# A change to a kernel

A Trainium2 kernel in raw Bass. Each change is traced through the code before it is run; then its result is given, and at the end why.

## The inputs

From the reference program:

~~~python
kernel_name = 'mk_gnn_resnorm_d4_gnn_r8_5d72dd'
~~~

The reference program's inputs, by name, type and shape:

~~~text
x: float32 [6250, 128]
src: int32 [106250]
dst: int32 [106250]
edge_attr_32: float32 [106250, 32]
edge_type_8: int32 [106250]
L0_gnn_coeffs_t: float32 [3]
L0_gnn_lin_weight: float32 [3, 128, 128]
L0_gnn_lin_bias: float32 [3, 128]
L0_gnn_att_src: float32 [3, 1, 4, 32]
L0_gnn_att_dst: float32 [3, 1, 4, 32]
L1_gnn_W1: float32 [160, 256]
L1_gnn_b1: float32 [256]
L1_gnn_g1: float32 [256]
L1_gnn_be1: float32 [256]
L1_gnn_W2: float32 [256, 128]
L1_gnn_b2: float32 [128]
L1_gnn_Wu: float32 [256, 128]
L1_gnn_bu: float32 [128]
L1_gnn_gu: float32 [128]
L1_gnn_beu: float32 [128]
L2_gnn_W: float32 [8, 128, 128]
L2_gnn_bias_term: float32 [8, 128]
L2_gnn_gate_weight: float32 [8, 128, 1]
L2_gnn_gate_bias: float32 [8, 1]
L2_gnn_loop_weight: float32 [128, 128]
L3_gnn_W: float32 [128, 128]
L3_gnn_att_src: float32 [1, 4, 32]
L3_gnn_att_dst: float32 [1, 4, 32]
L3_gnn_bias: float32 [128]
L3_gnn_gamma: float32 [128]
L3_gnn_beta: float32 [128]
~~~

## The kernel

This version passes the check below. Parts that the changes do not touch are left out, as marked.

~~~python
import concourse.bass as bass
from concourse import mybir
import numpy as np
from collections import namedtuple
from contextlib import ExitStack, contextmanager
F32 = mybir.dt.float32
I32 = mybir.dt.int32
ALU = mybir.AluOpType
ACT = mybir.ActivationFunctionType
AX = mybir.AxisListType
MAX_OVER_PARTITIONS = bass.bass_isa.ReduceOp.max
P = 128
F = 128
H = 4
C = F // H
HID = 2 * F
ED = 32
R = 8
T = 8
STACK = P // 32
GE = T * P
HOT_ON_ACT = 3
RING = 4
ONE, AS = F, F + 1
TAB = AS + 2 * H
SUMS = AS + H
EPS = 1e-5
SOFTMAX_EPS = 1e-16
SLOPE = 0.2
SPREAD = 20.0
BIG = 3.0e38
Shapes = namedtuple("Shapes", "N E NT NP NW NG NB NBATCH BN")
Step = namedtuple("Step", "n slot visit group col base")
def shapes_of(n, e):
    nb = 7
    nbatch = n // (P * nb) + 1
    nbatch += 1 - nbatch % 2
    nt = nbatch * nb
    ng = -(-e // (GE * RING)) * RING
    return Shapes(n, e, nt, nt * P, nt * P + P, ng, nb, nbatch, nb * P)
def wait(eng, sem, value):
    if isinstance(value, int) and value <= 0:
        return
    eng.wait_ge(sem, value)
# ... lines 45 to 51 left out
    def at(n, k, visit):
        for stage, lags in stages:
            steps = []
            for lag in lags:
                inside = not isinstance(n, int) or 0 <= n - lag < sh.NG
                steps.append(Step(n - lag, (k - lag) % RING, visit + (k - lag) // RING, n - lag, n - lag, None) if inside else None)
            if any(st is not None for st in steps):
                stage(*steps)
# ... lines 60 to 68 left out
def uses_before(i, k):
    return (i - k) // 2
def uses_of(sh, k):
    return (sh.NBATCH + 1 - k) // 2
def sweep(eng, sh, stages):
    def at(n, parity):
        for fn, lag in stages:
            if not isinstance(n, int) or 0 <= n - lag < sh.NBATCH:
                fn(n - lag, (parity - lag) % 2)
# ... lines 78 to 86 left out
class Net:
    def __init__(self, nc, ctx, sh, ins, out):
        self.nc, self.ctx, self.sh, self.ins, self.out = nc, ctx, sh, ins, out
        self.phases = 0
        def sb(name, shape, dt=F32):
            return ctx.enter_context(nc.sbuf_tensor(name, shape, dt))
        self.x = sb("x_nodes", [P, sh.NT, F])
        self.acc = sb("acc_t", [P, 2, sh.NW])
# ... lines 95 to 110 left out
        def dram(name, shape, dt=F32):
            return nc.dram_tensor(name, shape, dt, kind="Internal").ap()
# ... lines 113 to 118 left out
def phase(net, names, rings=()):
    nc = net.nc
    net.phases += 1
    tag = f"_{net.phases}"
    sems = {n: nc.alloc_semaphore(n + tag) for n in names}
    for n in rings:
        sems[n] = [nc.alloc_semaphore(f"{n}{i}{tag}") for i in range(RING)]
    handles = []
    for s in sems.values():
        handles += s if isinstance(s, list) else [s]
    with ExitStack() as ctx:
        def sb(name, shape, dt=F32):
            return ctx.enter_context(nc.sbuf_tensor(name + tag, shape, dt))
        def ps(name, shape):
            return ctx.enter_context(nc.psum_tensor(name + tag, shape, F32))
        scope = namedtuple("Scope", ["sb", "ps", "block"] + list(sems))
        with nc.Block() as block:
            yield scope(sb, ps, block, **sems)
    nc.clear_and_free_semaphores(handles)
    nc.all_engine_barrier()
def tiled(ap, n, width):
    return ap.unsqueeze(2).broadcast_to([P, n, width])
def over_tiles(ap, n, width):
    return ap.unsqueeze(1).broadcast_to([P, n, width])
def one_tile(buf, t):
    return buf[:, bass.ds(t, 1), :].rearrange("p t f -> p (t f)")
def moments(nc, sh, six, buf, i):
    for t in range(sh.NB):
        nc.vector.bn_stats(one_tile(six, i * sh.NB + t), one_tile(buf, i * sh.NB + t))
# ... lines 148 to 168 left out
    dve.drain()
    dve.scalar_tensor_tensor(shift, mean2, -0.5, scale, ALU.mult, ALU.mult)
    dve.drain().then_inc(s.factors, 1)
def root(nc, s, n, scale, work):
    nc.scalar.wait_ge(s.variance, n)
    nc.scalar.activation(scale, work[:, 2, :], ACT.Sqrt).then_inc(s.rooted, 1)
    nc.scalar.wait_ge(s.factors, n)
def normalise_on_act(nc, sh, out, buf, scale, shift, i):
    for t in range(sh.NB):
        tile = i * sh.NB + t
        last = nc.scalar.activation(one_tile(out, tile), one_tile(buf, tile), ACT.Identity,
                                    scale=scale[:, bass.ds(tile, 1)], bias=shift[:, bass.ds(tile, 1)])
    return last
def normalise_on_dve(nc, sh, out, buf, scale, shift, i):
    for t in range(sh.NB):
        tile = i * sh.NB + t
        last = nc.vector.tensor_scalar(one_tile(out, tile), one_tile(buf, tile), scale[:, bass.ds(tile, 1)],
                                       shift[:, bass.ds(tile, 1)], ALU.mult, ALU.add)
    return last
def prepare(net):
    nc, sh, a = net.nc, net.sh, net.ins
    names = ["loaded", "x_in", "combined", "turned", "turned_copied", "folded", "folded_copied",
             "checked", "check_copied", "check_turned", "index_in", "index_done", "index_out",
             "flag_max", "flag_row"]
    with phase(net, names) as s:
        lw = s.sb("lin_w", [P, 3, F])
        mix = s.sb("mix", [P, 3])
        wo = s.sb("w_out_in", [P, 2, F])
        wi = s.sb("w_in_out", [P, F])
        att = s.sb("att_cols", [P, 2, 3])
        att3 = s.sb("att3_cols", [P, 2])
        acol = s.sb("acol", [P, 2, 2])
        heads = s.sb("heads", [P, H])
        fold = s.sb("fold", [P, 2, 2 * H])
        bcols = s.sb("bias_cols", [P, 3])
        bcol = s.sb("bias_col", [P, 1])
        brow3 = s.sb("bias_rows", [1, 3, F])
        row = s.sb("row", [1, 2, TAB])
        tmp = s.sb("tmp", [P, 3])
        dst_i = s.sb("dst_i", [P, sh.NG, T], I32)
        src_i = s.sb("src_i", [P, sh.NG, T], I32)
        typ_i = s.sb("typ_i", [P, sh.NG, T], I32)
        rel = s.sb("rel", [P, sh.NG, T])
        base_row = s.sb("base_row", [1, sh.NG])
        worst = s.sb("worst", [P, 2])
        worst_all = s.sb("worst_all", [P, 1])
        slow_i = s.sb("slow_i", [P, sh.NT], I32)
        pt = s.ps("pt", [P, 2, P])
        pf = s.ps("pf", [P, 512])
        pr = s.ps("pr", [P, 512])
        pb = s.ps("pb", [P, 512])
        LOADS = 19
        @s.block.sync
        def _(sp):
            loads = [
                (lw[:, :, :], a["L0_gnn_lin_weight"].rearrange("b o i -> o b i")),
                (mix[:, :], a["L0_gnn_coeffs_t"].partition_broadcast(P)),
                (wi[:, :], a["L3_gnn_W"]),
                (att[:, 0, :], a["L0_gnn_att_src"].rearrange("b q h c -> (q h c) b")),
                (att[:, 1, :], a["L0_gnn_att_dst"].rearrange("b q h c -> (q h c) b")),
# ... lines 229 to 244 left out
            with nc.allow_non_contiguous_dma(reason="small weights, once"):
                for to, of in loads:
                    sp.dma_start(to, of).then_inc(s.loaded, 16)
                sp.dma_start(net.x[:, :, :], a["x"].rearrange("(t p) f -> p t f", p=P)).then_inc(s.x_in, 16)
                sp.wait_ge(s.index_done, 1)
                sp.dma_start(net.rel_index, src_i[:, :, :]).then_inc(s.index_out, 16)
            sp.wait_ge(s.index_out, 16)
            sp.wait_ge(s.x_in, 16)
        @s.block.vector
        def _(dve):
            dve.wait_ge(s.loaded, 16 * LOADS)
            def mixed(out, parts):
                nc.vector.tensor_scalar(out, parts[0], mix[0:out.shape[0], 0:1], None, ALU.mult)
                for b in (1, 2):
                    dve.drain()
                    nc.vector.scalar_tensor_tensor(out, parts[b], mix[0:out.shape[0], b:b + 1], out, ALU.mult, ALU.add)
                dve.drain()
# ... lines 262 to 312 left out
        def _(pool):
            pool.wait_ge(s.flag_max, 1)
            nc.gpsimd.partition_all_reduce(worst_all[:, :], worst[:, 0:1], P, MAX_OVER_PARTITIONS).then_inc(s.flag_row, 1)
        @s.block.tensor
        def _(pe):
            pe.wait_ge(s.combined, 1)
            nc.tensor.transpose(pt[:, 0, :], wo[:, 0, :], net.ident[:, :])
            nc.tensor.transpose(pt[:, 1, :], wi[:, :], net.ident[:, :]).then_inc(s.turned, 1)
            pe.wait_ge(s.turned_copied, 1)
            nc.tensor.matmul(pf[:, 0:2 * H], wo[:, 0, :], fold[:, 0, :], start=True, stop=True)
            nc.tensor.matmul(pf[:, 16:16 + 2 * H], wo[:, 1, :], fold[:, 1, :], start=True, stop=True)
            nc.tensor.matmul(pf[0:1, 64:64 + 2 * H], bcol[:, :], fold[:, 0, :], start=True, stop=True).then_inc(s.folded, 1)
            pe.wait_ge(s.checked, 1)
            nc.tensor.matmul(pr[:, 0:2 * TAB], net.ones_row[:, :], row[:, :, :].rearrange("p l c -> p (l c)"), start=True, stop=True)
            nc.tensor.matmul(pb[:, 0:sh.NG], net.ones_row[:, :], base_row[:, :], start=True, stop=True).then_inc(s.check_copied, 1)
def halves(sh):
    return [slice(0, 4), slice(4, sh.NB)]
def turn_nodes(net, s, xb, xt, px):
    nc, sh = net.nc, net.sh
    def stage(i, k):
        wait(nc.gpsimd, s.x_turned, i - 1)
        nc.gpsimd.sem_inc(s.pool_passed, 1)
        nc.gpsimd.tensor_copy(xb[:, k, :, :], net.x[:, bass.ds(i * sh.NB, sh.NB), :]).then_inc(s.x_staged, 1)
    def turn(i, k):
        nc.tensor.wait_ge(s.x_staged, i + 1)
        wait(nc.tensor, s.xt_ready, i - 1)
        for t in range(sh.NB):
            last = nc.tensor.transpose(px[k][:, t, :], xb[:, k, t, :], net.ident[:, :])
        last.then_inc(s.x_turned, 1)
    def copy(i, k):
        nc.scalar.wait_ge(s.x_turned, i + 1)
        wait(nc.scalar, s.product, i - 1)
        nc.scalar.copy(xt[:, k, :, :], px[k][:, 0:sh.NB, :]).then_inc(s.xt_ready, 1)
    return stage, turn, copy
def gat_tables(net, layer, keep_self):
    nc, sh = net.nc, net.sh
    names = ["pool_passed", "x_staged", "x_turned", "xt_ready", "product", "half_product", "evacuated", "tab_done", "kept", "stored0", "stored1",
             "bound", "bound_all", "adc_done", "adc_stored", "zero_done", "sp_passed"]
    with phase(net, names) as s:
        xb = s.sb("xb", [P, 2, sh.NB, F])
        xt = s.sb("xt", [P, 2, sh.NB, P])
        tab = s.sb("tab", [P, 2, sh.NB, TAB])
        most = s.sb("most", [P, 2 * H])
        most_all = s.sb("most_all", [P, 2 * H])
        spread_all = s.sb("spread_all", [1, H + 1])
        work = s.sb("work", [P, sh.NT, H])
        zeros = s.sb("zeros", [P, 2 * H])
        px = [s.ps(f"px{k}", [P, 8, P]) for k in range(2)]
        ph = s.ps("ph", [P, 8, 2 * P])
        w = net.gat_w[layer]
        table = net.gat_table.rearrange("(t p) c -> p t c", p=P)
        stored = [s.stored0, s.stored1]
        stage, turn, copy = turn_nodes(net, s, xb, xt, px)
        @s.block.scalar
        def _(act):
            def keep(i, k):
                act.wait_ge(s.tab_done, i + 1)
                nc.scalar.copy(net.h_self[:, bass.ds(i * sh.NB, sh.NB), :], tab[:, k, :, 0:F]).then_inc(s.kept, 1)
            sweep(act, sh, [(copy, 0)] + ([(keep, 1)] if keep_self else []))
        @s.block.tensor
        def _(pe):
            def multiply(i, k):
                pe.wait_ge(s.xt_ready, i + 1)
                for q, half in enumerate(halves(sh)):
                    wait(pe, s.evacuated, 2 * i - 1 + q)
                    for t in range(half.start, half.stop):
                        last = nc.tensor.matmul(ph[:, t, 0:TAB], xt[:, k, t, :], w[:, :], start=True, stop=True)
                    last.then_inc(s.half_product, 1)
                pe.drain().then_inc(s.product, 1)
            sweep(pe, sh, [(turn, 0), (multiply, 1)])
        @s.block.vector
        def _(dve):
            nc.vector.memset(zeros[:, :], 0.0)
            dve.drain().then_inc(s.zero_done, 1)
            def evacuate(i, k):
                wait(dve, stored[k], uses_before(i, k) * 16)
                if keep_self:
                    wait(dve, s.kept, i - 1)
                for q, half in enumerate(halves(sh)):
                    dve.wait_ge(s.half_product, 2 * i + q + 1)
                    nc.vector.tensor_tensor(tab[:, k, half, :], ph[:, half, 0:TAB], over_tiles(net.gat_row[:, layer, :], half.stop - half.start, TAB), ALU.add).then_inc(s.evacuated, 1)
                dve.drain().then_inc(s.tab_done, 1)
                nc.vector.tensor_copy(net.att[:, bass.ds(i * sh.NB, sh.NB), :], tab[:, k, :, AS:TAB])
            sweep(dve, sh, [(evacuate, 0)])
# ... lines 397 to 400 left out
            nc.vector.tensor_scalar(most[:, H:2 * H], most[:, H:2 * H], -1.0, None, ALU.mult)
            dve.drain().then_inc(s.bound, 1)
            nc.vector.tensor_copy(net.adc[:, :, 0:H], net.att[:, :, H:2 * H])
            dve.wait_ge(s.bound_all, 1)
            nc.vector.tensor_tensor(work[:, :, :], net.att[:, :, H:2 * H], over_tiles(most_all[:, 0:H], sh.NT, H), ALU.add)
            nc.vector.tensor_tensor(spread_all[:, 0:H], most_all[0:1, 0:H], most_all[0:1, H:2 * H], ALU.add)
# ... lines 407 to 410 left out
            nc.vector.scalar_tensor_tensor(net.adc[:, :, H:2 * H], work[:, :, :], SLOPE, work[:, :, :], ALU.mult, ALU.max)
            dve.drain().then_inc(s.adc_done, 1)
        @s.block.gpsimd
        def _(pool):
            sweep(pool, sh, [(stage, 0)])
            nc.gpsimd.memset(net.acc[:, 0, :], 0.0)
            nc.gpsimd.memset(net.den[:, :], 0.0)
            pool.wait_ge(s.bound, 1)
            nc.gpsimd.partition_all_reduce(most_all[:, :], most[:, :], P, MAX_OVER_PARTITIONS).then_inc(s.bound_all, 1)
        @s.block.sync
        def _(sp):
            def store(i, k):
                sp.wait_ge(s.tab_done, i + 1)
                sp.sem_inc(s.sp_passed, 1)
                sp.dma_start(table[:, bass.ds(i * sh.NB, sh.NB), :], tab[:, k, :, :]).then_inc(stored[k], 16)
            sp.wait_ge(s.zero_done, 1)
            sp.dma_start(net.adc_table[sh.NP:sh.NW, :], zeros[:, :]).then_inc(s.adc_stored, 16)
            sweep(sp, sh, [(store, 0)])
            sp.wait_ge(s.adc_done, 1)
            sp.dma_start(net.adc_table[0:sh.NP, :].rearrange("(t p) c -> p t c", p=P), net.adc[:, :, :]).then_inc(s.adc_stored, 16)
            for k in range(2):
                wait(sp, stored[k], uses_of(sh, k) * 16)
            sp.wait_ge(s.adc_stored, 32)
def segment_max(net, keep_self):
    nc, sh, a = net.nc, net.sh, net.ins
    names = ["started", "loaded", "gathered", "spread_over", "head_done", "c_done", "c_stored", "sp_passed",
             "pool_passed", "dve_passed"]
    with phase(net, names) as s:
        idx = s.sb("idx", [P, T], I32)
        drow = s.sb("drow", [P, GE], I32)
        rows = s.sb("rows", [P, T, TAB])
        away = s.sb("away", [P, GE])
        cand = s.sb("cand", [P, GE])
        best = s.sb("best", [P, 1])
        most = s.sb("most", [P, sh.NT, H])
        work = s.sb("work", [P, sh.NT, H])
        iota_base = s.sb("iota_base", [P, 1])
        p_as = s.ps("p_as", [P, GE])
        def where_wide(eng, body):
            narrow = eng.value_load(net.narrow[0:1, 0:1], min_val=0, max_val=1)
            with eng.If(narrow == 0):
                body()
        @s.block.sync
        def _(sp):
            def body():
                with sp.Fori(0, sh.NG) as g:
                    wait(sp, s.head_done, g * H)
                    sp.sem_inc(s.sp_passed, 1)
                    sp.dma_start(idx[:, :], a["src_cols"][bass.ds(g, 1), :, :].rearrange("g p t -> p (g t)")).then_inc(s.loaded, 16)
                    sp.dma_start(drow[:, :], a["dst_rows"][bass.ds(g, 1), :].rearrange("g e -> (g e)").partition_broadcast(P)).then_inc(s.loaded, 16)
                sp.wait_ge(s.c_done, 1)
                sp.dma_start(net.adc_table[0:sh.NP, :].rearrange("(t p) c -> p t c", p=P), net.adc[:, :, :]).then_inc(s.c_stored, 16)
                sp.wait_ge(s.c_stored, 16)
            where_wide(sp, body)
        @s.block.gpsimd
        def _(pool):
            def body():
                with pool.Fori(0, sh.NG) as g:
                    pool.wait_ge(s.loaded, (g + 1) * 32)
                    pool.sem_inc(s.pool_passed, 1)
                    for t in range(T):
                        pool.indirect_dma_start(
                            out=rows[:, t, :], out_offset=None, in_=net.gat_table[:, :],
                            in_offset=bass.IndirectOffsetOnAxis(ap=idx[:, t:t + 1], axis=0),
                        ).then_inc(s.gathered, 16)
            where_wide(pool, body)
        @s.block.tensor
        def _(pe):
            def body():
                with pe.Fori(0, sh.NG) as g:
                    pe.wait_ge(s.gathered, (g + 1) * 16 * T)
                    for h in range(H):
                        wait(pe, s.head_done, g * H + h)
                        for t in range(T):
                            last = nc.tensor.matmul(p_as[:, t * P:(t + 1) * P], rows[:, t, AS + h:AS + h + 1].broadcast_to([P, P]),
                                                    net.ident[:, :], start=True, stop=True)
                        last.then_inc(s.spread_over, 1)
            where_wide(pe, body)
        @s.block.vector
# ... lines 490 to 520 left out
def pick(eng, net, program):
    if net.only is not None:
        program(net.only)
        return
    fits = eng.value_load(net.fits[0:1, 0:1], min_val=0, max_val=1)
    with eng.If(fits == 1):
        program(True)
    with eng.Else():
        program(False)
def window(eng, net, st, fast):
    if not fast:
        return st.base
    return eng.value_load(net.base_i[0:1, bass.ds(st.group, 1)], min_val=0, max_val=net.sh.NP - 1)
def base_column(net, st, fast):
    table = net.fast_base if fast else net.slow_base
    return table[:, bass.ds(st.col, 1)]
def edge_pass(net, kind):
# ... lines 538 to 544 left out
    with phase(net, names, rings) as s:
# ... lines 546 to 578 left out
        def depth(fast, k):
            return k if fast else 1
# ... lines 581 to 609 left out
        def _(pool):
            def gather(st, fast):
                pool.wait_ge(s.index_in[st.slot], (st.visit + 1) * 16)
                wait(pool, s.summed, st.n - depth(fast, RING) + 1)
                pool.sem_inc(s.pool_passed, 1)
                for t in range(T):
                    pool.indirect_dma_start(
                        out=rows[:, st.slot, t, :], out_offset=None, in_=table[:, :],
                        in_offset=bass.IndirectOffsetOnAxis(ap=idx[:, st.slot, t:t + 1], axis=0),
                    ).then_inc(s.gathered[st.slot], 16)
            pick(pool, net, lambda fast: drive(pool, sh, [(lambda st: gather(st, fast), [0])], fast))
        @s.block.vector
        def _(dve):
            def one_hot(st, fast):
                k = st.slot % 2
                dve.wait_ge(s.operands_in[st.slot], (st.visit + 1) * operands)
                wait(dve, s.summed, st.n - depth(fast, RING) + 1)
                nc.vector.tensor_scalar(reld[:, st.slot, :], dsts[:, st.slot, :], base_column(net, st, fast), None, ALU.subtract)
                dve.drain()
                nc.vector.tensor_tensor(hot[:, st.slot, 0:by_dve, :], tiled(reld[:, st.slot, 0:by_dve], by_dve, P), over_tiles(net.iota_row[:, :], by_dve, P), ALU.is_equal).then_inc(s.onehot, 1)
                if gat:
                    wait(dve, s.adc_gathered, st.n - depth(fast, 2) + 1)
                    nc.vector.tensor_tensor(iota_base[:, k:k + 1], net.iota_col[:, :], base_column(net, st, fast), ALU.add)
                    dve.drain()
                    nc.vector.tensor_scalar(hot_t[:, k, :], drow[:, st.slot, :], iota_base[:, k:k + 1], None, ALU.is_equal).then_inc(s.turned_onehot, 1)
            def logits(st, fast):
                k = st.slot % 2
                dve.wait_ge(s.adc_gathered, st.n + 1)
                dve.wait_ge(s.gathered[st.slot], (st.visit + 1) * 16 * T)
                wait(dve, s.weights_ready, st.n - depth(fast, 2) + 1)
                zk = z[:, k, :].rearrange("p (t h) -> p t h", h=H)
# ... lines 641 to 648 left out
            def weigh(st, fast):
                dve.wait_ge(s.weights_ready, st.n + 1)
                hr = rows[:, st.slot, :, 0:F].rearrange("p t (h c) -> p t h c", c=C)
                wt = rows[:, st.slot, :, AS:AS + H].unsqueeze(3).broadcast_to([P, T, H, C])
                nc.vector.tensor_tensor(hr, hr, wt, ALU.mult).then_inc(s.messages, 1)
            def pre(st, fast):
                dve.wait_ge(s.gathered[st.slot], (st.visit + 1) * 16 * T)
                for half in range(2):
                    dve.wait_ge(s.edge_product, 2 * st.n + half + 1)
                    tt = slice(half * T // 2, (half + 1) * T // 2)
                    nc.vector.tensor_tensor(rows[:, st.slot, tt, :], rows[:, st.slot, tt, :], p_pre[half][:, :, :], ALU.add).then_inc(s.pre, 1)
            def scale(st, fast):
                dve.wait_ge(s.deviation, st.n + 1)
                nc.vector.reciprocal(stats[:, st.slot, 1, :], stats[:, st.slot, 0, :])
                dve.drain()
                for t in range(T):
                    nc.vector.scalar_tensor_tensor(rows[:, st.slot, t, :], rows[:, st.slot, t, :], stats[:, st.slot, 1, t:t + 1], gamma[:, :], ALU.mult, ALU.mult)
                dve.drain()
                nc.vector.tensor_tensor(rows[:, st.slot, :, :], rows[:, st.slot, :, :], over_tiles(beta[:, :], T, HID), ALU.add).then_inc(s.scaled, 1)
            def add(st, fast):
                k = st.slot % 2
                first = window(dve, net, st, fast)
                if gat:
                    dve.wait_ge(s.sums_turned, st.n + 1)
                    part, dpart = net.acc[:, 0, bass.ds(first, P)], net.den[:, bass.ds(first, P)]
                    nc.vector.tensor_tensor(part, part, p_turn[k][:, 0:P], ALU.add)
                    nc.vector.tensor_tensor(dpart, dpart, p_turn[k][0:1 + H, P:2 * P], ALU.add)
                elif mlp:
                    dve.wait_ge(s.summed, st.n + 1)
                    part = net.acc[:, :, bass.ds(first, P)]
                    nc.vector.tensor_tensor(part, part, p_sum[k][:, :, :], ALU.add)
                else:
                    dve.wait_ge(s.summed, st.n + 1)
                    part = net.acc[:, 0, bass.ds(first, P)]
                    nc.vector.tensor_tensor(part, part, p_sum[k][:, 0:P], ALU.add)
                dve.drain().then_inc(s.added, 1)
            if mlp:
                nc.vector.memset(eps[:, :], EPS)
                nc.vector.tensor_scalar(minus_iota[:, :], net.iota_row[:, :], -1.0, None, ALU.mult)
                nc.vector.memset(w1e[:, :, :], 0.0)
                dve.drain().then_inc(s.w1e_zero, 1)
                dve.wait_ge(s.weights_in, 16 * (STACK + 2))
                for j in range(STACK):
                    block = w1e[j * ED:(j + 1) * ED, j, :]
                    mean = w1em[j * ED:(j + 1) * ED, :]
                    nc.vector.tensor_reduce(mean, block, AX.X, ALU.add)
                    dve.drain()
                    nc.vector.tensor_scalar(mean, mean, -1.0 / HID, None, ALU.mult)
                    dve.drain()
                    nc.vector.tensor_scalar(block, block, mean, None, ALU.add)
                    dve.drain()
            dve.drain().then_inc(s.always, 1)
            def program(fast):
                def of(stage):
                    return lambda *steps: stage(*steps, fast)
                if gat:
                    stages = [(of(logits), [1]), (of(one_hot), [0]), (of(weigh), [1]), (of(add), [2])]
# ... lines 706 to 716 left out
        def _(act):
            def weights(st, fast):
                k = st.slot % 2
                act.wait_ge(s.logits, st.n + 1)
                nc.scalar.activation(rows[:, st.slot, :, AS:AS + H], z[:, k, :].rearrange("p (t h) -> p t h", h=H), ACT.Exp).then_inc(s.weights_ready, 1)
            def copy_sums(st, fast):
                k = st.slot % 2
                act.wait_ge(s.summed, st.n + 1)
                wait(act, s.sums_turned, st.n - depth(fast, 2) + 1)
                nc.scalar.copy(sums[:, k, :], p_sum[k][:, 0:SUMS]).then_inc(s.sums_copied, 1)
            def square(st, fast):
                k = st.slot % 2
                wait(act, s.scaled, st.n - depth(fast, RING) + 1)
                for t in range(T):
                    if t % (T // 2) == 0:
                        act.wait_ge(s.pre, 2 * st.n + t // (T // 2) + 1)
                    nc.scalar.activation(junk[:, t, :], rows[:, st.slot, t, :], ACT.Square, accum_out=stats[:, st.slot, 0, t:t + 1])
                act.drain()
                nc.scalar.activation(stats[:, st.slot, 0, :], stats[:, st.slot, 0, :], ACT.Sqrt, scale=1.0 / HID, bias=eps[:, 0:1]).then_inc(s.deviation, 1)
            def one_hot(st, fast):
                act.wait_ge(s.onehot, st.n + 1)
                for t in range(by_dve, T):
                    nc.scalar.activation(hot[:, st.slot, t, :], minus_iota[:, :], ACT.Abs, bias=reld[:, st.slot, t:t + 1])
                act.drain()
                rest = hot[:, st.slot, by_dve:T, :]
                nc.scalar.activation(rest, rest, ACT.Relu, scale=-1.0, bias=1.0).then_inc(s.onehot_rest, 1)
            def gelu(st, fast):
                k = st.slot % 2
                act.wait_ge(s.scaled, st.n + 1)
                nc.scalar.activation(rows[:, st.slot, :, :], rows[:, st.slot, :, :], ACT.Gelu).then_inc(s.hidden, 1)
            def program(fast):
                def of(stage):
                    return lambda *steps: stage(*steps, fast)
                if gat:
                    stages = [(of(weights), [1]), (of(copy_sums), [1])]
                else:
                    stages = [(of(one_hot), [0]), (of(square), [0]), (of(gelu), [1 if fast else 0])]
                drive(act, sh, stages, fast)
# ... lines 755 to 758 left out
            def spread_adc(st, fast):
                k = st.slot % 2
                pe.wait_ge(s.turned_onehot, st.n + 1)
                pe.wait_ge(s.operands_in[st.slot], (st.visit + 1) * operands)
                wait(pe, s.logits, st.n - depth(fast, 2) + 1)
                for t in range(T):
                    last = nc.tensor.matmul(p_adc[k][:, t, 0:2 * H], hot_t[:, k, t * P:(t + 1) * P], adw[:, st.slot, :], start=True, stop=True)
                last.then_inc(s.adc_gathered, 1)
            def edges(st, fast):
                pe.wait_ge(s.operands_in[st.slot], (st.visit + 1) * operands)
                for half in range(2):
                    wait(pe, s.pre, 2 * st.n - 1 + half if fast else 2 * st.n)
                    for j in range(T // 2):
                        last = nc.tensor.matmul(p_pre[half][:, j, :], eat[:, st.slot, half, :], w1e[:, j, :], start=True, stop=True)
                    last.then_inc(s.edge_product, 1)
# ... lines 774 to 794 left out
            def turn(st, fast):
                k = st.slot % 2
                pe.wait_ge(s.sums_copied, st.n + 1)
                wait(pe, s.added, st.n - depth(fast, 2) + 1)
                nc.tensor.transpose(p_turn[k][:, 0:P], sums[:, k, 0:F], net.ident[:, :])
                nc.tensor.transpose(p_turn[k][0:1 + H, P:2 * P], sums[:, k, ONE:SUMS], net.ident[:, :]).then_inc(s.sums_turned, 1)
            def program(fast):
                def of(stage):
                    return lambda *steps: stage(*steps, fast)
                if gat:
                    stages = [(of(turn), [2]), (of(spread_adc), [0]), (of(add_up), [1])]
                    if not fast:
                        stages = [(of(spread_adc), [0]), (of(add_up), [0]), (of(turn), [0])]
                elif mlp:
                    stages = [(of(edges), [0]), (of(add_up), [2 if fast else 0])]
                else:
                    stages = [(of(add_up), [0])]
                drive(pe, sh, stages, fast)
# ... lines 813 to 843 left out
            def store(i):
                sp.dma_start(out[:, bass.ds(i * nb, nb), :], net.x[:, bass.ds(i * nb, nb), :]).then_inc(s.stored, 16)
# ... lines 846 to 856 left out
        def _(pool):
            if not last:
                return
            pool.wait_ge(s.self_weights, 1)
            with pool.Fori(0, sh.NBATCH) as i:
                own = net.h_self[:, bass.ds(i * nb, nb), :].rearrange("p t (h c) -> p t h c", c=C)
                nc.gpsimd.tensor_tensor(own, own, e[:, bass.ds(i * nb, nb), :].unsqueeze(3).broadcast_to([P, nb, H, C]), ALU.mult).then_inc(s.self_done, 1)
# ... lines 864 to 868 left out
            def stage(i, k):
                wait(act, s.turned, i - 1)
                nc.scalar.copy(accb[:, k, :, :], net.acc[:, 0, bass.ds(i * sh.BN, sh.BN)].rearrange("p (t n) -> p t n", n=P))
                nc.scalar.copy(denb[:, k, :, :], net.den[:, bass.ds(i * sh.BN, sh.BN)].rearrange("p (t n) -> p t n", n=P))
                act.drain().then_inc(s.staged, 1)
# ... lines 874 to 884 left out
        def _(pe):
            def turn(i, k):
                pe.wait_ge(s.staged, i + 1)
                wait(pe, s.used, i - 1)
                for t in range(nb):
                    nc.tensor.transpose(pa[k][:, t, :], accb[:, k, t, :], net.ident[:, :])
                    end = nc.tensor.transpose(pd[k][:, t, 0:1 + H], denb[:, k, t, :], net.ident[0:1 + H, 0:1 + H])
                end.then_inc(s.turned, 1)
            sweep(pe, sh, [(turn, 0)])
        @s.block.vector
        def _(dve):
            def by_head(ap):
                return ap.rearrange("p t (h c) -> p t h c", c=C)
            def per_head(ap):
                return ap.unsqueeze(3).broadcast_to([P, nb, H, C])
# ... lines 900 to 954 left out
def mlp_tables(net):
# ... lines 956 to 958 left out
    with phase(net, names) as s:
# ... lines 960 to 971 left out
        def _(pool):
            sweep(pool, sh, [(stage, 0)])
            nc.gpsimd.memset(net.acc[:, 0, :], 0.0)
            nc.gpsimd.memset(net.acc[:, 1, :], 0.0)
        @s.block.scalar
        def _(act):
            sweep(act, sh, [(copy, 0)])
        @s.block.tensor
        def _(pe):
            def multiply(i, k):
                pe.wait_ge(s.xt_ready, i + 1)
                for q, half in enumerate(halves(sh)):
                    wait(pe, s.evacuated, 2 * i - 1 + q)
                    for t in range(half.start, half.stop):
                        last = nc.tensor.matmul(ph[:, t, :], xt[:, k, t, :], w[:, :], start=True, stop=True)
                    last.then_inc(s.half_product, 1)
                pe.drain().then_inc(s.product, 1)
            pe.wait_ge(s.w_done, 1)
            sweep(pe, sh, [(turn, 0), (multiply, 1)])
        @s.block.vector
        def _(dve):
            def evacuate(i, k):
                wait(dve, stored[k], uses_before(i, k) * 16)
                for q, half in enumerate(halves(sh)):
                    dve.wait_ge(s.half_product, 2 * i + q + 1)
                    nc.vector.tensor_tensor(tab[:, k, half, :], ph[:, half, :], over_tiles(b[:, :], half.stop - half.start, HID), ALU.add).then_inc(s.evacuated, 1)
            dve.wait_ge(s.w_in, 32)
            nc.vector.tensor_reduce(m[:, 0:1], w[:, :], AX.X, ALU.add)
            nc.vector.tensor_reduce(m[:, 1:2], b[:, :], AX.X, ALU.add)
            dve.drain()
            nc.vector.tensor_scalar(m[:, :], m[:, :], -1.0 / HID, None, ALU.mult)
            dve.drain()
            nc.vector.tensor_scalar(w[:, :], w[:, :], m[:, 0:1], None, ALU.add)
            nc.vector.tensor_scalar(b[:, :], b[:, :], m[:, 1:2], None, ALU.add)
            dve.drain().then_inc(s.w_done, 1)
            sweep(dve, sh, [(evacuate, 0)])
        @s.block.sync
        def _(sp):
            def store(i, k):
                sp.wait_ge(s.evacuated, 2 * i + 2)
                sp.sem_inc(s.sp_passed, 1)
                sp.dma_start(table[:, bass.ds(i * sh.NB, sh.NB), :], tab[:, k, :, :]).then_inc(stored[k], 16)
            sp.dma_start(w[:, :], a["L1_gnn_W1"][0:F, :]).then_inc(s.w_in, 16)
            sp.dma_start(b[:, :], a["L1_gnn_b1"].partition_broadcast(P)).then_inc(s.w_in, 16)
            sweep(sp, sh, [(store, 0)])
            for k in range(2):
                wait(sp, stored[k], uses_of(sh, k) * 16)
def mlp_finish(net):
    nc, sh, a = net.nc, net.sh, net.ins
    names = ["w_in", "w2_turned", "w2_copied", "w2u", "w2u_ready", "pool_passed", "x_staged", "x_turned", "sums_staged", "xt_ready", "product", "read",
             "variance", "rooted", "normed", "scaled", "activated", "factors", "act_passed"]
    with phase(net, names) as s:
        w2 = s.sb("w2", [P, 2, F])
        w2t = s.sb("w2t", [P, 2, F])
        b2 = s.sb("b2", [P, 1])
        wu = s.sb("wu", [P, 2, F])
        w2u = s.sb("w2u", [P, 3, F])
        vec = s.sb("vec", [P, 3, F])
        xb = s.sb("xb", [P, 2, sh.NB, F])
        xt = s.sb("xt", [P, 2, sh.NB, P])
        sums = s.sb("sums", [P, 2, 2, sh.NB, P])
        o = s.sb("o", [P, sh.NT, F])
        six = s.sb("six", [P, sh.NT, 6])
        work = s.sb("work", [P, 4, sh.NT])
        scale = s.sb("scale", [P, sh.NT])
        shift = s.sb("shift", [P, sh.NT])
        px = [s.ps(f"px{k}", [P, 8, P]) for k in range(2)]
        pu = [s.ps(f"pu{k}", [P, 8, P]) for k in range(2)]
        nb = sh.NB
        on_act = max(1, sh.NBATCH // 2)
        stage, turn, copy = turn_nodes(net, s, xb, xt, px)
        @s.block.sync
        def _(sp):
            for to, of in [(w2[:, :, :], a["L1_gnn_W2"].rearrange("(k p) o -> p k o", p=P)),
                           (b2[:, :], a["L1_gnn_b2"].unsqueeze(1)),
                           (wu[:, :, :], a["L1_gnn_Wu"].rearrange("(k p) o -> p k o", p=P)),
                           (vec[:, 2, :], a["L1_gnn_bu"].partition_broadcast(P)),
                           (vec[:, 0, :], a["L1_gnn_gu"].partition_broadcast(P)),
                           (vec[:, 1, :], a["L1_gnn_beu"].partition_broadcast(P))]:
                sp.dma_start(to, of).then_inc(s.w_in, 16)
        @s.block.gpsimd
        def _(pool):
            sweep(pool, sh, [(stage, 0)])
        @s.block.scalar
        def _(act):
            def stage_sums(i, k):
                wait(act, s.product, i - 1)
                for b in range(2):
                    nc.scalar.copy(sums[:, k, b, :, :], net.acc[:, b, bass.ds(i * sh.BN, sh.BN)].rearrange("p (t n) -> p t n", n=P))
                act.drain().then_inc(s.sums_staged, 1)
            def normalise(i, k):
                normalise_on_act(nc, sh, o, o, scale, shift, i)
                act.drain().then_inc(s.normed, 1)
            def gelu(i, k):
                act.wait_ge(s.scaled, i + 1)
                act.sem_inc(s.act_passed, 1)
                nc.scalar.activation(o[:, bass.ds(i * nb, nb), :], o[:, bass.ds(i * nb, nb), :], ACT.Gelu).then_inc(s.activated, 1)
# ... lines 1069 to 1075 left out
        def _(pe):
            def multiply(i, k):
                pe.wait_ge(s.xt_ready, i + 1)
                pe.wait_ge(s.sums_staged, i + 1)
                wait(pe, s.read, i - 1)
                for t in range(nb):
                    nc.tensor.matmul(pu[k][:, t, :], xt[:, k, t, :], wu[:, 0, :], start=True, stop=False)
                    nc.tensor.matmul(pu[k][:, t, :], sums[:, k, 0, t, :], w2u[:, 0, :], start=False, stop=False)
                    last = nc.tensor.matmul(pu[k][:, t, :], sums[:, k, 1, t, :], w2u[:, 1, :], start=False, stop=True)
                last.then_inc(s.product, 1)
            pe.wait_ge(s.w_in, 96)
            for k in range(2):
                last = nc.tensor.transpose(pu[0][:, k, :], w2[:, k, :], net.ident[:, :])
            last.then_inc(s.w2_turned, 1)
            pe.wait_ge(s.w2_copied, 1)
            for k in range(2):
                nc.tensor.matmul(pu[1][:, k, :], w2t[:, k, :], wu[:, 1, :], start=True, stop=True)
            nc.tensor.matmul(pu[1][:, 2, :], b2[:, 0:1].broadcast_to([P, P]), wu[:, 1, :], start=True, stop=True).then_inc(s.w2u, 1)
            pe.wait_ge(s.w2u_ready, 1)
            sweep(pe, sh, [(turn, 0), (multiply, 1)])
        @s.block.vector
        def _(dve):
            def join(i, k):
                tiles = bass.ds(i * nb, nb)
                dve.wait_ge(s.product, i + 1)
                nc.vector.tensor_tensor(o[:, tiles, :], pu[k][:, 0:nb, :], over_tiles(vec[:, 2, :], nb, F), ALU.add)
                dve.drain().then_inc(s.read, 1)
                for t in range(nb):
                    tile = one_tile(o, i * nb + t)
                    nc.vector.scalar_tensor_tensor(tile, w2u[:, 2, :], net.degree[:, bass.ds(i * nb + t, 1)], tile, ALU.mult, ALU.add)
                dve.drain()
                moments(nc, sh, six, o, i)
            def affine(i, k):
                tiles = bass.ds(i * nb, nb)
                dve.wait_ge(s.normed, i + 1)
                nc.vector.tensor_tensor(o[:, tiles, :], o[:, tiles, :], over_tiles(vec[:, 0, :], nb, F), ALU.mult)
                dve.drain()
                nc.vector.tensor_tensor(o[:, tiles, :], o[:, tiles, :], over_tiles(vec[:, 1, :], nb, F), ALU.add)
                dve.drain().then_inc(s.scaled, 1)
            def residual(i, k):
                tiles = bass.ds(i * nb, nb)
                dve.wait_ge(s.activated, i + 1)
                nc.vector.scalar_tensor_tensor(net.x[:, tiles, :], net.x[:, tiles, :], 2.0, o[:, tiles, :], ALU.mult, ALU.add)
                dve.drain()
                moments(nc, sh, six, net.x, i)
            dve.wait_ge(s.w2_turned, 1)
            nc.vector.tensor_copy(w2t[:, :, :], pu[0][:, 0:2, :])
            dve.drain().then_inc(s.w2_copied, 1)
            dve.wait_ge(s.w2u, 1)
            nc.vector.tensor_copy(w2u[:, :, :], pu[1][:, 0:3, :])
            dve.drain().then_inc(s.w2u_ready, 1)
            sweep(dve, sh, [(join, 0)])
            dve.drain()
            norm_factors(nc, s, 1, scale[:, :], shift[:, :], six, work)
            sweep(dve, sh, [(affine, 0), (residual, 1)])
            dve.drain()
            norm_factors(nc, s, 2, scale[:, :], shift[:, :], six, work)
            if on_act < sh.NBATCH:
                with dve.Fori(on_act, sh.NBATCH) as i:
                    normalise_on_dve(nc, sh, net.x, net.x, scale, shift, i)
def rel_tables(net):
    nc, sh, a = net.nc, net.sh, net.ins
    names = ["w_in", "folded", "pool_passed", "x_staged", "x_turned", "xt_ready", "product", "read", "gate_product", "gate_logits", "gate_ready",
             "bias_product", "bias_copied",
             "dve_scaled", "act_scaled", "stored0", "stored1", "sp_passed"]
    with phase(net, names) as s:
        w = s.sb("w", [P, R, F])
        b = s.sb("b", [P, R, F])
        gw = s.sb("gw", [P, R, F])
        wg = s.sb("wg", [P, R])
        bg = s.sb("bg", [1, R])
        gb = s.sb("gb", [1, R])
        work = s.sb("work", [P, R, F])
        bg_all = s.sb("bg_all", [P, R])
        logit = s.sb("logit", [P, 2, sh.NB, R])
        xb = s.sb("xb", [P, 2, sh.NB, F])
        xt = s.sb("xt", [P, 2, sh.NB, P])
        gate = s.sb("gate", [P, 2, sh.NB, R])
        tab = s.sb("tab", [P, 2, sh.NB, R, F])
        px = s.ps("px", [P, 8, P])
        ph = [s.ps(f"ph{k}", [P, R, F]) for k in range(2)]
        pg = [s.ps(f"pg{k}", [P, sh.NB, 64]) for k in range(2)]
        stored = [s.stored0, s.stored1]
        table = net.rel_table.rearrange("(t p r) f -> t p (r f)", p=P, r=R)
        by_dve = 4
        def bank(k, t):
            return (k * sh.NB + t) % 2
        @s.block.gpsimd
        def _(pool):
            def stage(i, k):
                wait(pool, s.x_turned, i - 1)
                pool.sem_inc(s.pool_passed, 1)
                nc.gpsimd.tensor_copy(xb[:, k, :, :], net.x[:, bass.ds(i * sh.NB, sh.NB), :]).then_inc(s.x_staged, 1)
            sweep(pool, sh, [(stage, 0)])
            nc.gpsimd.memset(net.acc[:, 0, :], 0.0)
        @s.block.scalar
        def _(act):
            def copy(i, k):
                act.wait_ge(s.x_turned, i + 1)
                wait(act, s.product, (i - 1) * sh.NB)
                nc.scalar.copy(xt[:, k, :, :], px[:, 0:sh.NB, :]).then_inc(s.xt_ready, 1)
            def gates(i, k):
                act.wait_ge(s.gate_logits, i + 1)
                wait(act, stored[k], uses_before(i, k) * sh.NB * 16)
                nc.scalar.activation(gate[:, k, :, :], logit[:, k, :, :], ACT.Sigmoid).then_inc(s.gate_ready, 1)
                act.wait_ge(s.gate_ready, i + 1)
                for t in range(sh.NB):
                    act.wait_ge(s.read, i * sh.NB + t + 1)
                    for r in range(by_dve, R):
                        last = nc.scalar.activation(tab[:, k, t, r, :], tab[:, k, t, r, :], ACT.Copy, scale=gate[:, k, t, r:r + 1])
                    last.then_inc(s.act_scaled, 1)
# ... lines 1187 to 1189 left out
            def turn(i, k):
                pe.wait_ge(s.x_staged, i + 1)
                wait(pe, s.xt_ready, i)
                for t in range(sh.NB):
                    last = nc.tensor.transpose(px[:, t, :], xb[:, k, t, :], net.ident[:, :])
                last.then_inc(s.x_turned, 1)
# ... lines 1196 to 1215 left out
            def fill(i, k):
                dve.wait_ge(s.gate_product, i + 1)
                wait(dve, s.gate_ready, i - 1)
                nc.vector.tensor_tensor(logit[:, k, :, :], pg[k][:, :, 0:R], over_tiles(bg_all[:, :], sh.NB, R), ALU.add).then_inc(s.gate_logits, 1)
                wait(dve, stored[k], uses_before(i, k) * sh.NB * 16)
                for t in range(sh.NB):
                    dve.wait_ge(s.product, i * sh.NB + t + 1)
                    nc.vector.tensor_tensor(tab[:, k, t, :, :], ph[bank(k, t)][:, :, :], b[:, :, :], ALU.add).then_inc(s.read, 1)
                    dve.drain()
                    if t == 0:
                        dve.wait_ge(s.gate_ready, i + 1)
                    nc.vector.tensor_tensor(tab[:, k, t, 0:by_dve, :], tab[:, k, t, 0:by_dve, :], tiled(gate[:, k, t, 0:by_dve], by_dve, F), ALU.mult).then_inc(s.dve_scaled, 1)
# ... lines 1228 to 1244 left out
            def store(i, k):
                for t in range(sh.NB):
                    sp.wait_ge(s.dve_scaled, i * sh.NB + t + 1)
                    sp.wait_ge(s.act_scaled, i * sh.NB + t + 1)
                    sp.sem_inc(s.sp_passed, 1)
                    sp.dma_start(table[bass.ds(i * sh.NB + t, 1), :, :].rearrange("t p c -> p (t c)"),
                                 tab[:, k, t, :, :].rearrange("p r f -> p (r f)")).then_inc(stored[k], 16)
# ... lines 1252 to 1277 left out
        def _(sp):
            sp.dma_start(lw[:, :], a["L2_gnn_loop_weight"]).then_inc(s.w_in, 16)
        @s.block.gpsimd
        def _(pool):
            sweep(pool, sh, [(stage, 0)])
        @s.block.scalar
        def _(act):
            def stage_sums(i, k):
                wait(act, s.product, i - 1)
                nc.scalar.copy(sums[:, k, :, :], net.acc[:, 0, bass.ds(i * sh.BN, sh.BN)].rearrange("p (t n) -> p t n", n=P)).then_inc(s.sums_staged, 1)
            sweep(act, sh, [(stage_sums, 0), (copy, 0)])
            root(nc, s, 1, scale[:, :], work)
            with act.Fori(0, on_act) as i:
                normalise_on_act(nc, sh, net.x, net.x, scale, shift, i)
        @s.block.tensor
        def _(pe):
            def multiply(i, k):
                pe.wait_ge(s.xt_ready, i + 1)
                pe.wait_ge(s.sums_staged, i + 1)
                wait(pe, s.read, i - 1)
                for t in range(nb):
                    nc.tensor.matmul(pu[k][:, t, :], sums[:, k, t, :], net.ident[:, :], start=True, stop=False)
                    last = nc.tensor.matmul(pu[k][:, t, :], xt[:, k, t, :], lw[:, :], start=False, stop=True)
                last.then_inc(s.product, 1)
            pe.wait_ge(s.w_in, 16)
            sweep(pe, sh, [(turn, 0), (multiply, 1)])
        @s.block.vector
        def _(dve):
            def residual(i, k):
                tiles = bass.ds(i * nb, nb)
                dve.wait_ge(s.product, i + 1)
                nc.vector.scalar_tensor_tensor(net.x[:, tiles, :], pu[k][:, 0:nb, :], 0.0, net.x[:, tiles, :], ALU.max, ALU.add)
                dve.drain().then_inc(s.read, 1)
                moments(nc, sh, six, net.x, i)
# ... lines 1312 to 1317 left out
def build(nc, sh, ins, out, only=None):
    with ExitStack() as ctx:
        net = Net(nc, ctx, sh, ins, out)
        net.only = only
# ... lines 1322 to 1336 left out
WEIGHTS = ["L0_gnn_coeffs_t", "L0_gnn_lin_weight", "L0_gnn_lin_bias", "L0_gnn_att_src", "L0_gnn_att_dst",
# ... lines 1338 to 1342 left out
    def padded(a, n, fill):
        out = np.full((n,) + a.shape[1:], fill, a.dtype)
        out[:a.shape[0]] = a
        return out
# ... lines 1347 to 1366 left out
def program(nc, inputs, only=None):
    sh = shapes_of(inputs["x"].shape[0], inputs["src"].shape[0])
    arrays, aps = {}, {}
    for name, v in layout(sh, inputs).items():
        arrays[f"in_{name}"] = v
        aps[name] = nc.dram_tensor(f"in_{name}", v.shape, mybir.dt.from_np(v.dtype), kind="ExternalInput").ap()
    out = nc.dram_tensor("out", (sh.NP, F), F32, kind="ExternalOutput").ap()
    build(nc, sh, aps, out, only)
    return arrays
def kernel(**inputs):
    import concourse.bacc as bacc
    from concourse.bass_utils import run_bass_kernel_spmd
    nc = bacc.Bacc("TRN2", target_bir_lowering=False, num_devices=1)
    arrays = program(nc, inputs)
    r = run_bass_kernel_spmd(nc, [arrays], core_ids=[0])
    return r.results[0]["out"][:inputs["x"].shape[0]]
~~~

## The check

Each version is built for the chip and then run in the instruction-level simulator with its race detector on. The run must end, and the outputs must be finite and agree with the reference within bounds. A version can fail by a data race, a semaphore race, a deadlock, NaN or inf, wrong values, a read of memory that it has not written, or a refusal by the build. The simulator fills memory that was never written with NaN and refuses most reads of bytes that still belong to an earlier tile.

## Change 1, to the kernel above

~~~diff
--- before.py
+++ after.py
@@ -187,8 +187,8 @@
     return last
 def prepare(net):
     nc, sh, a = net.nc, net.sh, net.ins
-    names = ["loaded", "x_in", "combined", "turned", "turned_copied", "folded", "folded_copied",
-             "checked", "check_copied", "check_turned", "index_in", "index_done", "index_out",
+    names = ["loaded", "x_in", "combined", "turned", "turned_copied", "folded",
+             "checked", "check_copied", "index_done", "index_out",
              "flag_max", "flag_row"]
     with phase(net, names) as s:
         lw = s.sb("lin_w", [P, 3, F])
@@ -346,8 +346,8 @@
     return stage, turn, copy
 def gat_tables(net, layer, keep_self):
     nc, sh = net.nc, net.sh
-    names = ["pool_passed", "x_staged", "x_turned", "xt_ready", "product", "half_product", "evacuated", "tab_done", "kept", "stored0", "stored1",
-             "bound", "bound_all", "adc_done", "adc_stored", "zero_done", "sp_passed"]
+    names = ["pool_passed", "x_staged", "x_turned", "xt_ready", "product", "half_product", "evacuated",
+             "tab_done", "kept", "stored0", "stored1", "bound", "bound_all", "adc_done", "adc_stored", "zero_done", "sp_passed"]
     with phase(net, names) as s:
         xb = s.sb("xb", [P, 2, sh.NB, F])
         xt = s.sb("xt", [P, 2, sh.NB, P])
@@ -433,7 +433,7 @@
             sp.wait_ge(s.adc_stored, 32)
 def segment_max(net, keep_self):
     nc, sh, a = net.nc, net.sh, net.ins
-    names = ["started", "loaded", "gathered", "spread_over", "head_done", "c_done", "c_stored", "sp_passed",
+    names = ["loaded", "gathered", "spread_over", "head_done", "c_done", "c_stored", "sp_passed",
              "pool_passed", "dve_passed"]
     with phase(net, names) as s:
         idx = s.sb("idx", [P, T], I32)
@@ -672,16 +672,16 @@
                     dve.wait_ge(s.sums_turned, st.n + 1)
                     part, dpart = net.acc[:, 0, bass.ds(first, P)], net.den[:, bass.ds(first, P)]
                     nc.vector.tensor_tensor(part, part, p_turn[k][:, 0:P], ALU.add)
-                    nc.vector.tensor_tensor(dpart, dpart, p_turn[k][0:1 + H, P:2 * P], ALU.add)
+                    end = nc.vector.tensor_tensor(dpart, dpart, p_turn[k][0:1 + H, P:2 * P], ALU.add)
                 elif mlp:
                     dve.wait_ge(s.summed, st.n + 1)
                     part = net.acc[:, :, bass.ds(first, P)]
-                    nc.vector.tensor_tensor(part, part, p_sum[k][:, :, :], ALU.add)
+                    end = nc.vector.tensor_tensor(part, part, p_sum[k][:, :, :], ALU.add)
                 else:
                     dve.wait_ge(s.summed, st.n + 1)
                     part = net.acc[:, 0, bass.ds(first, P)]
-                    nc.vector.tensor_tensor(part, part, p_sum[k][:, 0:P], ALU.add)
-                dve.drain().then_inc(s.added, 1)
+                    end = nc.vector.tensor_tensor(part, part, p_sum[k][:, 0:P], ALU.add)
+                end.then_inc(s.added, 1)
             if mlp:
                 nc.vector.memset(eps[:, :], EPS)
                 nc.vector.tensor_scalar(minus_iota[:, :], net.iota_row[:, :], -1.0, None, ALU.mult)
@@ -1018,7 +1018,8 @@
                 wait(sp, stored[k], uses_of(sh, k) * 16)
 def mlp_finish(net):
     nc, sh, a = net.nc, net.sh, net.ins
-    names = ["w_in", "w2_turned", "w2_copied", "w2u", "w2u_ready", "pool_passed", "x_staged", "x_turned", "sums_staged", "xt_ready", "product", "read",
+    names = ["w_in", "w2_turned", "w2_copied", "w2u", "w2u_ready", "pool_passed", "x_staged", "x_turned",
+             "sums_staged", "xt_ready", "product", "read",
              "variance", "rooted", "normed", "scaled", "activated", "factors", "act_passed"]
     with phase(net, names) as s:
         w2 = s.sb("w2", [P, 2, F])
@@ -1135,7 +1136,8 @@
                     normalise_on_dve(nc, sh, net.x, net.x, scale, shift, i)
 def rel_tables(net):
     nc, sh, a = net.nc, net.sh, net.ins
-    names = ["w_in", "folded", "pool_passed", "x_staged", "x_turned", "xt_ready", "product", "read", "gate_product", "gate_logits", "gate_ready",
+    names = ["w_in", "folded", "pool_passed", "x_staged", "x_turned", "xt_ready", "product", "read",
+             "gate_product", "gate_logits", "gate_ready",
              "bias_product", "bias_copied",
              "dve_scaled", "act_scaled", "stored0", "stored1", "sp_passed"]
     with phase(net, names) as s:
~~~

### Trace

1. The hunks in order.
 - `prepare`: the names `folded_copied`, `check_turned` and `index_in` leave the semaphore list.
 - `gat_tables`: the same 17 names are wrapped onto other lines.
 - `segment_max`: `started` leaves the list.
 - `add` in `edge_pass`: `dve.drain().then_inc(s.added, 1)` becomes `end.then_inc(s.added, 1)`, where `end` is the last `tensor_tensor` of each branch. It touches `net.acc`, `net.den`, `p_turn[k]`, `p_sum[k]` and `added`.
 - `mlp_finish`, `rel_tables`: lists are wrapped.

2. Removed names: does any printed line still use one? In `prepare` the printed lines use `loaded`, `x_in`, `index_done`, `index_out`, `flag_max`, `flag_row`, `combined`, `turned`, `turned_copied`, `folded`, `checked` and `check_copied`; all remain. The `s.index_in[st.slot]` in `gather` belongs to the edge pass's own scope. In `segment_max` the printed bodies use `loaded`, `gathered`, `spread_over`, `head_done`, `c_done`, `c_stored`, `sp_passed` and `pool_passed`; `started` appears nowhere. Parts of both functions are left out, so a hidden use cannot be checked; no printed one exists.

3. Wrapped lists: `gat_tables` counts 11 + 6 = 17 before and 7 + 10 = 17 after, with the same names. `mlp_finish` keeps 19. `rel_tables` keeps its names, split after `read`. Order is kept, so nothing changes at run time.

4. `added` as a release of PSUM. `turn` does `wait(pe, s.added, st.n - depth(fast, 2) + 1)` before rewriting `p_turn[k]`. For n = 2, fast, k = 0, it needs `added` >= 1, which `add(0)` gives once. Does the increment on the second `tensor_tensor` cover the first, which reads `p_turn[k][:, 0:P]`? The Trainium skill's PSUM page says an increment attached to an engine instruction fires on that instruction's completion, and that VectorE's queue is strict FIFO. The first read precedes the second on the same pipe, so the release covers it. The count stays one per group in every branch, and `end` is bound in all three. For the PSUM reuse this is sound.

5. The drain had a second role. `add` is a read-modify-write: `part` is both input and output, at `bass.ds(first, P)`. Two successive calls on overlapping windows form a read after write on VectorE. The skill's VectorE page states that the implicit flush does not make such a pair safe, and that a semaphore or an intervening DVE op removes the staleness it measured. This kernel puts a `dve.drain()` between such pairs, as in `one_hot` between `reld` and its reader. What orders `add(n)` before `add(n+1)` now?

6. Middle trip, gat, fast. The printed list is `[(of(logits), [1]), (of(one_hot), [0]), (of(weigh), [1]), (of(add), [2])]`. At trip n = 10 the order is `logits(9)`, `one_hot(10)`, `weigh(9)`, `add(8)`; at n = 11 it is `logits(10)`, `one_hot(11)`, `weigh(10)`, `add(9)`. Between `add(8)` and `add(9)` lies `one_hot(11)`, which has a `dve.drain()` after `reld`. That drain flushes `add(8)`. The middle trips are closed.

7. First trips. At n = 0 only `one_hot(0)` runs; at n = 1 `logits(0)`, `one_hot(1)`, `weigh(0)`; at n = 2 `add(0)` comes last; at n = 3 `one_hot(3)` drains before `add(1)`. These close as in step 6.

8. Last trips. `at` keeps a stage only when `0 <= n - lag < sh.NG`. Take NG = 8.
 - n = 7: `logits(6)`, `one_hot(7)`, `weigh(6)`, `add(5)`.
 - n = 8: `logits(7)`, no `one_hot`, `weigh(7)`, `add(6)`. Whether `logits` drains is in left-out lines; `add(5)` to `add(6)` may be closed there.
 - n = 9: `logits(8)`, `one_hot(9)` and `weigh(8)` are out of range, so only `add(7)` runs.

 So `add(6)` is followed on VectorE by `add(7)` with no drain and no data instruction of another stage between. Only `value_load` of the base and `dve.wait_ge(s.sums_turned, 8)` come between. The body of `drive` is left out, but its `at` and the lag 2 are printed, and the tail must run for the last groups to be added.

9. Can that wait order the pair? `sums_turned` = 8 comes from `turn(7)`, which waits for `added` >= 7 - 2 + 1 = 6, meaning `add(5)`. It also waits for `sums_copied` >= 8, hence `summed` from `add_up(7)`, which depends on the data of `weigh(7)`, issued before `add(6)`. No link in this chain waits for `add(6)`, which would be `added` = 7. `value_load` makes no such edge in the printed code. Within each `add`, `part` is followed by `dpart`, so the `acc` pair has one DVE op between; the `den` write of `add(6)` and the `acc` read of `add(7)` are neighbours, and the next op reads `dpart`. The skill's measured remedy of one intervening op may spare values on silicon, yet no completion edge is formed, and a race detector looks for an edge.

10. Do the windows meet? Each covers P = 128 columns, moving by the base of its group. The base layout is left out. A fast group's 1024 edges must lie inside one 128-node window, so neighbouring groups sorted by destination would move by fewer than 128 columns or little more; groups padded up to a multiple of RING could share a base. Overlap is likely, not proved.

11. Slow path: `depth` is 1, so `turn(n)` waits `added` >= n, which is `add(n-1)`; the pair is ordered through PE. This closes for gat if the fast program is not taken. For mlp, `add_up` has lag 2 when fast, so a similar bare tail is plausible, but the DVE stage list and the waits of `add_up` are left out. After the pass, `nc.all_engine_barrier()` separates `acc` from its later readers.

12. Weighing. Name removals and line wraps look inert, PSUM release is intact, and no count changes. The remaining fault is the tail of the fast gat pass: `add(NG-1)` reads `acc` and `den` columns that `add(NG-2)` wrote, on one engine, with neither drain nor semaphore between. The forecast is a data race, dependent on the fast program running and the last two windows overlapping; stale sums would be the secondary sign.

Verdict before the run: it fails with a data race (chance of passing: 22 in 100).

### Result

The version failed with a data race.

~~~text
RaceCondition: Single-core race (core 0)
READ(acc_t) without proper synchronization with prior op WRITE(acc_t) which is DVE instruction #1214, but this READ is only synchronized with DVE instructions through #1213.
Prior Instruction I-1853 : DVE TensorTensor out=[dt.float32@acc_t_set:R[DVE_tmp_1856][[12800, 128], [1, 128]]] in=[dt.float32@acc_t_set:R[DVE_tmp_1856][[12800, 128], [1, 128]], dt.float32@p_turn0_4_set:[[512, 128], [1, 128]]] op=AluOpType.add 
Current Instruction I-1871 : DVE TensorTensor out=[dt.float32@acc_t_set:R[DVE_tmp_1874][[12800, 128], [1, 128]]] in=[dt.float32@acc_t_set:R[DVE_tmp_1874][[12800, 128], [1, 128]], dt.float32@p_turn1_4_set:[[512, 128], [1, 128]]] op=AluOpType.add 
~~~

## Trying a fix

Steps 8 and 9 name this fault. NG is a multiple of 4, so `p_turn0` in I-1853 fits `add(NG-2)` and `p_turn1` in I-1871 fits `add(NG-1)`. The read of `acc_t` is synchronized through #1213, one short of write #1214. A completion edge between successive adds must be supplied.

~~~diff
--- before.py
+++ after.py
@@ -669,4 +669,5 @@
                 k = st.slot % 2
                 first = window(dve, net, st, fast)
+                wait(dve, s.added, st.n)
                 if gat:
                     dve.wait_ge(s.sums_turned, st.n + 1)
~~~

`added` reaches `st.n` exactly when `add(0)` to `add(n-1)` have completed, so every branch's read of `acc`, and of `den`, follows the earlier write. The first add skips the wait or waits for zero. The increment stays on `end`, its count is unchanged, and no cycle arises, since the wait needs only earlier adds. The risks are left-out DVE stages that leaned on the removed drain, and one more register expression; both look small. Chance of passing: 88 in 100.

The patched version passed the check.

The run confirms that the wait on `added` satisfies the check; the patched version was not run on a chip. It cures the fault: the data operations of each `add` now start behind the completion of the previous `add`, and the increment stays on `end`. It gives up any overlap between successive adds, disjoint windows included. The line also covers the mlp and last branches; no run showed whether they need it.

## Why change 1 failed

Rule, from the message: a read on VectorE of that engine's own earlier write needs a completion edge, and the Trainium skill's VectorE page agrees that queue order does not supply one. Before the change, the `dve.drain()` that closed each `add` protected these lines. Harm on a chip is unclear: the `dpart` operation lies between, and that page reports that one intervening operation removed the staleness it measured.

The trace in hindsight. Steps 8 and 9 decided it, and they hold: a bare tail trip, and a wait chain that never reaches the previous `add`. The result settles step 10's doubt for the check only: the two windows were treated as touching, and how bases are laid out remains unseen. It also makes it likely that the fast program was the one reported. Steps 8, 9 and 10 leaned on left-out lines of `drive`, `logits`, `add_up` and the base layout. The mlp tail suspected in step 11 is not settled: the failing run stopped before it could show, and the patched version has the wait in that branch too.

To carry over. When a drain that carries an increment is replaced by an increment on the last instruction, check whether the drain also ordered a later access on the same engine to what was written before it, here the read of the next read-modify-write, and trace the pipeline's final trips, where the other stages' drains are gone.
